# A change to a kernel

A Trainium2 kernel in Tile for eight cores. Each change is traced through the code before it is run; then its result is given, and at the end why.

## The inputs

From the reference program:

~~~python
kernel_name = 'mk_macaron_d1_jaxref_r8_2dfe1f'
_drawn_inputs = setup_float32
def setup_float32(seed: int=0):
    np.random.seed(seed)
    _w = jnp.asarray
    def _L0_attn_setup():
        import jax, jax.numpy as jnp
        import numpy as np
        HEADS = 16
        DIM_HEAD = 64
        SEG = 64
        THETA = 10000.0
        NEG_INF = -1e+30
        def _rotate_half(t):
            t2 = t.reshape(*t.shape[:-1], t.shape[-1] // 2, 2)
            return jnp.stack((-t2[..., 1], t2[..., 0]), axis=-1).reshape(t.shape)
        key = jax.random.key(0)
        ks = jax.random.split(key, 4)
        b, n, d = (2, 512, 128)
        dim_inner = HEADS * DIM_HEAD
        seq = jax.random.normal(ks[0], (b, n, d), dtype=jnp.float32)
        g_norm = jnp.ones((d,), dtype=jnp.float32)
        W_qkv = jax.random.normal(ks[1], (d, 3 * dim_inner), dtype=jnp.float32) * d ** (-0.5)
        W_out = jax.random.normal(ks[2], (dim_inner, d), dtype=jnp.float32) * dim_inner ** (-0.5)
        pm = jax.random.normal(ks[3], (2, HEADS, 16, DIM_HEAD), dtype=jnp.float32) * 0.02
        return {'seq': seq, 'g_norm': g_norm, 'W_qkv': W_qkv, 'W_out': W_out, 'pm': pm}
    _L0_attn_in = _L0_attn_setup()
    def _L0_ffn_setup():
        import jax, jax.numpy as jnp
        import numpy as np
        D_MODEL = 128
        N_EXPERTS = 8
        TOP_K = 2
        HIDDEN = 4 * D_MODEL
        key = jax.random.key(0)
        ks = jax.random.split(key, 6)
        B, S = (2, 256)
        x = jax.random.normal(ks[0], (B, S, D_MODEL), dtype=jnp.float32)
        shared_w1 = jax.random.normal(ks[1], (HIDDEN, D_MODEL), dtype=jnp.float32) * 0.02
        shared_w2 = jax.random.normal(ks[2], (D_MODEL, HIDDEN), dtype=jnp.float32) * 0.02
        experts_w1 = jax.random.normal(ks[3], (N_EXPERTS, HIDDEN, D_MODEL), dtype=jnp.float32) * 0.02
        experts_w2 = jax.random.normal(ks[4], (N_EXPERTS, D_MODEL, HIDDEN), dtype=jnp.float32) * 0.02
        gate_w = jax.random.normal(ks[5], (N_EXPERTS, D_MODEL), dtype=jnp.float32) * 0.02
        return {'x': x, 'shared_w1': shared_w1, 'shared_w2': shared_w2, 'experts_w1': experts_w1, 'experts_w2': experts_w2, 'gate_w': gate_w}
    _L0_ffn_in = _L0_ffn_setup()
    _d = {'L0_attn_seq': _L0_attn_in['seq'], 'L0_attn_g_norm': _L0_attn_in['g_norm'], 'L0_attn_W_qkv': _L0_attn_in['W_qkv'], 'L0_attn_W_out': _L0_attn_in['W_out'], 'L0_attn_pm': _L0_attn_in['pm'], 'L0_ffn_shared_w1': _L0_ffn_in['shared_w1'], 'L0_ffn_shared_w2': _L0_ffn_in['shared_w2'], 'L0_ffn_experts_w1': _L0_ffn_in['experts_w1'], 'L0_ffn_experts_w2': _L0_ffn_in['experts_w2'], 'L0_ffn_gate_w': _L0_ffn_in['gate_w']}
    _x0 = _d['L0_attn_seq']
    _d['L0_attn_seq'] = jax.random.normal(jax.random.fold_in(jax.random.key(0), 1), (8, 256, 128), dtype=_x0.dtype)
    del _x0
    return _d
def setup_float32(seed=0):
    import zlib
    import numpy as np
    out = dict(_drawn_inputs(seed))
    spreads = {'L0_attn_g_norm': (1.0, 0.2)}
    factors = {'L0_attn_pm': 31.897}
    for name, (base, spread) in spreads.items():
        noise = np.random.default_rng([zlib.crc32(name.encode()), seed]).standard_normal(out[name].shape)
        drawn = base * np.exp(spread * noise) if base else spread * noise
        out[name] = jnp.asarray(drawn.astype(out[name].dtype))
    for name, factor in factors.items():
        out[name] = (out[name] * factor).astype(out[name].dtype)
    return out
def setup_inputs():
    return {k: jnp.asarray(v).astype(jnp.bfloat16) for k, v in setup_float32(0).items()}
~~~

## The kernel

This version passes the check below.

~~~python
import numpy as np
import ml_dtypes
import concourse.bass as bass
import concourse.tile as tile
from concourse import mybir
BF = mybir.dt.bfloat16
F32 = mybir.dt.float32
AF = mybir.ActivationFunctionType
OP = mybir.AluOpType
AX = mybir.AxisListType
NEG = -1.0e30
BIG = 3.0e38
EPS_LN = 1e-5
EPS_RMS = float(np.finfo(np.float32).eps)
NWARM = 17
EPS_ATT = EPS_RMS * EPS_LN / (1.0 + EPS_RMS)
ALL = [list(range(8))]
def input_shard_spec():
    return {"L0_attn_seq": (("core_a", "core_b", "hbm"), None, None)}
def _consts():
    p = np.arange(128)
    c = p % 32
    t = np.arange(256)
    inv = 1.0 / (np.float32(10000.0) ** (np.arange(0, 64, 2, dtype=np.float32) / np.float32(64)))
    ang = t[None, :].astype(np.float32) * inv[c][:, None]
    cos, sin = np.cos(ang), np.sin(ang)
    i64 = np.arange(64)
    mask = np.where(i64[None, :] <= (p % 64)[:, None], 0.0, NEG)
    maskT = np.zeros((128, 64))
    maskT[64:] = np.where(i64[:, None] <= i64[None, :], 0.0, NEG)
    idd = np.concatenate([np.eye(64)] * 2)
    lsel = np.zeros((128, 4, 2, 64))
    psel = np.zeros((128, 2, 4, 16))
    dlt = np.zeros((128, 4))
    for seg in range(2):
        for h4 in range(4):
            for g in range(4):
                r = 32 * seg + h4 * 4 + g
                lsel[r, h4, seg] = -1.0
                psel[r, seg, h4] = -1.0
                dlt[r, g] = 1.0
    lsel[64:] = np.eye(64)[:, None, None, :]
    rt = np.zeros((128, 4, 64))
    rt[64:] = maskT[64:, None, :]
    hm = np.zeros((128, 8))
    sm = np.zeros((128, 2))
    for r in range(128):
        hm[r, r // 32] = 1.0
        hm[r, 4 + (r // 16) % 4] = 1.0
        sm[r, r // 64] = 1.0
    parts = [("ident", np.eye(128)), ("hm", hm), ("idd", idd), ("dlt", dlt), ("sm", sm), ("mask", mask), ("cos", cos), ("sin", sin),
             ("lsel", lsel.reshape(128, -1)), ("psel", psel.reshape(128, -1)), ("rt", rt.reshape(128, -1)), ("rt1", rt.reshape(128, -1))]
    off, o = {}, 0
    for n, a in parts:
        off[n] = (o, o + a.shape[1])
        o += a.shape[1]
    arr = np.concatenate([a for _, a in parts], axis=1).astype(ml_dtypes.bfloat16)
    return arr, off
def kernel(tc, ins, outs):
    nc = tc.nc
    with tc.tile_pool(name="w", bufs=1) as wp, tc.tile_pool(name="sb", bufs=1) as sb, \
            tc.tile_pool(name="wk", bufs=2) as wk:
        _body(nc, tc, ins, outs, wp, sb, wk)
def _body(nc, tc, ins, outs, wp, sb, wk):
    pp = tc.psum_pool(name="ps", bufs=1)
    ppool = pp.__enter__()
    ps = dict(n=0, h=[], y=[])
    def banks(h=None, y=None, hl="", yl=""):
        ps["h"], ps["y"] = h or ps["h"], y or ps["y"]
        ps["hl"], ps["yl"] = [int(c) for c in hl], [int(c) for c in yl]
    def bank(kind):
        if ps[kind + "l"]:
            return ps[kind + "l"].pop(0)
        ps[kind].append(ps[kind].pop(0))
        return ps[kind][-1]
    banks(hl="020020420420", yl="456" "6745" "67676767453")
    def ptile(shape, dt, b):
        ps["n"] += 1
        return ppool.tile(shape, dt, name=f"ps{ps['n']}", offset=2048 * b)
    def hps():
        return ptile([128, 2, 512], F32, bank("h"))
    def yps(shape=(128, 512), dt=F32):
        return ptile(list(shape), dt, bank("y"))
    arr, off = _consts()
    NA = off["hm"][1]
    cd = nc.inline_tensor(arr, name="kconst")
    xin = ins["L0_attn_seq"][0].rearrange("(c p) d -> p c d", p=128)
    xbf = sb.tile([128, 2, 128], BF, name="xbf")
    nc.sync.dma_start(out=xbf[:], in_=xin)
    warm = wp.tile([128, 256], BF, name="warm")
    nc.vector.memset(warm[:], 0.0)
    tiny = wp.tile([1, 8], F32, name="tiny")
    nc.scalar.activation(tiny[:, 0:1], warm[0:1, 0:1], AF.Silu)
    cst = wp.tile([128, arr.shape[1]], BF, name="cst")
    nc.scalar.dma_start(out=cst[:, 0:NA], in_=cd[:, 0:NA])
    def C(n, rows=slice(0, 128)):
        a, b = off[n]
        return cst[rows, a:b]
    ident = C("ident")
    gw = wp.tile([8, 128], BF, name="gw")
    nc.scalar.dma_start(out=gw[:], in_=ins["L0_ffn_gate_w"][:, :])
    gn = wp.tile([128, 1], BF, name="gn")
    nc.scalar.dma_start(out=gn[:], in_=ins["L0_attn_g_norm"].rearrange("(d o) -> d o", o=1))
    pmk = wp.tile([16, 1024], BF, name="pmk")
    nc.scalar.dma_start(out=pmk[:].rearrange("p (h d) -> p h d", d=64), in_=ins["L0_attn_pm"][0].rearrange("h p d -> p h d"))
    s1n = wp.tile([128, 4, 128], BF, name="s1n")
    nc.scalar.dma_start(out=s1n[:], in_=ins["L0_ffn_shared_w1"].rearrange("(p c) d -> p c d", c=4))
    s2n = wp.tile([128, 512], BF, name="s2n")
    nc.scalar.dma_start(out=s2n[:], in_=ins["L0_ffn_shared_w2"][:, :])
    w1T, w2T = [], []
    w1d = ins["L0_ffn_experts_w1"].rearrange("e h d -> (e h) d")
    w2d = ins["L0_ffn_experts_w2"].rearrange("e d h -> (e d) h")
    pmv = wp.tile([128, 4, 64], BF, name="pmv")
    def pm_loads():
        for s in range(2):
            nc.gpsimd.dma_start(out=pmv[64 * s:64 * s + 64], in_=ins["L0_attn_pm"][1].rearrange("(g h) p d -> (h p) g d", h=4))
    w1t, w2t = [], []
    for lo in range(0, 8, 2):
        w1t.append(wp.tile([128, 1, 1024], BF, name=f"w1_{lo}"))
        w2t.append(wp.tile([128, 4, 256], BF, name=f"w2_{lo}"))
        for r in range(2):
            w1T.append(lambda c, a=w1t[-1], r=r: a[:, 0, r * 512 + c * 128: r * 512 + c * 128 + 128])
            w2T.append(lambda c, b=w2t[-1], r=r: b[:, c, r * 128:(r + 1) * 128])
    for w, k in ((1, 0), (2, 0), (1, 1), (2, 1), (1, 2), (1, 3), (2, 2), (2, 3)):
        if w == 1:
            nc.sync.dma_start_transpose(out=w1t[k][:], in_=w1d[k * 1024:k * 1024 + 1024, :])
        else:
            nc.sync.dma_start_transpose(out=w2t[k][:], in_=w2d[k * 256:k * 256 + 256, :])
    sw1 = wp.tile([128, 4, 128], BF, name="sw1")
    sw2 = wp.tile([128, 4, 128], BF, name="sw2")
    w1T.append(lambda c: sw1[:, c, :])
    w2T.append(lambda c: sw2[:, c, :])
    wq = wp.tile([128, 3072], BF, name="wq")
    nc.sync.dma_start(out=wq[:, 0:2048], in_=ins["L0_attn_W_qkv"][:, 0:2048])
    nc.sync.dma_start(out=cst[:, NA:], in_=cd[:, NA:])
    nc.sync.dma_start(out=wq[:, 2048:3072], in_=ins["L0_attn_W_qkv"][:, 2048:3072])
    wo = wp.tile([128, 8, 128], BF, name="wo")
    nc.sync.dma_start(out=wo[:], in_=ins["L0_attn_W_out"].rearrange("(c p) d -> p c d", p=128))
    mhalf = wp.tile([128, 2], F32, name="mhalf")
    nc.gpsimd.memset(mhalf[:], -0.5)
    mv = wp.tile([128, 2, 8], F32, name="mv")
    nc.gpsimd.memset(mv[:], -BIG)
    lx = wp.tile([128, 2, 16], F32, name="lx")
    nc.gpsimd.memset(lx[:], -BIG)
    lsel, psel = C("lsel").rearrange("p (h j) -> p h j", j=128), C("psel")
    RT = [C(n).rearrange("p (g i) -> p g i", i=64) for n in ("rt", "rt1")]
    m2, vaug = [], []
    for T in range(2):
        c = wp.tile([128, 32], BF, name=f"m2_{T}")
        nc.gpsimd.memset(c[:], 0.0)
        m2.append(c)
        c = wp.tile([128, 16, 65], BF, name=f"vaug{T}")
        nc.gpsimd.memset(c[:, :, 64:65], 1.0)
        vaug.append(c)
    gwT = wp.tile([128, 8], BF, name="gwT")
    def ln_stats(xts, eps):
        n = len(xts)
        mvv = wk.tile([128, 2, 2], F32, name="bnag", tag="bnag")
        sts = []
        for xt in xts:
            st = wk.tile([128, 6], F32, name="bnst", tag="bnst")
            nc.vector.bn_stats(st[:], xt)
            sts.append(st)
        for i in range(n):
            nc.vector.bn_aggr(mvv[:, i], sts[i][:])
        rs = wk.tile([128, 2], F32, name="rs", tag="rs")
        nc.vector.tensor_scalar(mvv[:, 0:n, 1], mvv[:, 0:n, 1], scalar1=eps, scalar2=None, op0=OP.add)
        nc.gpsimd.tensor_tensor(rs[:, 0:n], mvv[:, 0:n, 1], mhalf[:, 0:n], OP.pow)
        return [(mvv[:, i], rs[:, i:i + 1]) for i in range(n)]
    def ln_xn(xt, mr):
        xn = wk.tile([128, 128], BF, name="xn", tag="xn")
        nc.vector.tensor_scalar(xn[:], xt, scalar1=mr[0][:, 0:1], scalar2=mr[1], op0=OP.subtract, op1=OP.mult)
        return xn
    def ln_tr(xn, big=False):
        if big:
            tp = hps()[:, 0, 0:64].bitcast(BF)
        else:
            tp = yps((128, 128), BF)[:]
        nc.tensor.transpose(tp, xn[:], ident)
        return tp
    def ln_evac(dst, tp, scale=None):
        if scale is None:
            nc.vector.tensor_copy(dst, tp)
        else:
            nc.vector.tensor_scalar(dst, tp, scalar1=scale, scalar2=None, op0=OP.mult)
    def gate_pe(xnTs):
        lp = yps()
        for i, x in enumerate(xnTs):
            nc.tensor.matmul(lp[:, i * 8:i * 8 + 8], x, gwT[:], start=True, stop=True, skip_group_check=True)
        return lp
    def gating(lp, Ts):
        n, t0 = len(Ts), Ts[0]
        L = lx[:, t0:t0 + n]
        nc.vector.tensor_copy(L[:, :, 0:8], lp[:, 0:8 * n].rearrange("p (n e) -> p n e", e=8))
        yield
        m8 = wk.tile([128, 2, 8], F32, name="m8", tag="m8")
        for i in range(n):
            nc.vector.max(m8[:, i], L[:, i, 0:8])
        d = wk.tile([128, 2], F32, name="gd", tag="gd")
        nc.gpsimd.tensor_tensor(d[:, 0:n], m8[:, 0:n, 0], m8[:, 0:n, 1], OP.subtract)
        w = wk.tile([128, 2, 8], F32, name="gw2", tag="gw2")
        for i in range(n):
            nc.gpsimd.tensor_scalar(w[:, i], L[:, i, 0:8], scalar1=m8[:, i, 0:1], scalar2=2.0, op0=OP.is_ge, op1=OP.mult)
        nc.gpsimd.tensor_scalar(w[:, 0:n], w[:, 0:n], scalar1=-1.0, scalar2=None, op0=OP.add)
        yield
        nc.vector.tensor_copy(mv[:, t0:t0 + n, 0:2], m8[:, 0:n, 0:2])
        yield
        L2 = wk.tile([128, 2, 16], F32, name="L2", tag="L2")
        for i in range(n):
            nc.vector.match_replace(out=L2[:, i], in_to_replace=mv[:, t0 + i], in_values=L[:, i], imm_value=BIG)
        q = wk.tile([128, 2, 8], F32, name="gq", tag="gq")
        nc.gpsimd.tensor_scalar(q[:, 0:n], L2[:, 0:n, 0:8], scalar1=1.0e38, scalar2=0.25, op0=OP.is_ge, op1=OP.mult)
        nc.gpsimd.tensor_tensor(w[:, 0:n], w[:, 0:n], q[:, 0:n], OP.mult)
        yield
        th = wk.tile([128, 2], F32, name="gp", tag="gp")
        nc.scalar.activation(th[:, 0:n], d[:, 0:n], AF.Tanh, scale=0.5)
        yield
        gt = wk.tile([128, 2, 8], F32, name="gt", tag="gt", bufs=3)
        for i in range(n):
            nc.vector.scalar_tensor_tensor(gt[:, i], w[:, i], th[:, i:i + 1], q[:, i], op0=OP.mult, op1=OP.add)
            gts[Ts[i]] = gt[:, i]
        yield
    def steps(g, n):
        for _ in range(n):
            next(g)
    GROUPS = [(0, 1), (2, 3), (8,), (4, 5), (6, 7)]
    def ffn_h(xnT, es, parts=1):
        n = 4 * len(es)
        hs = wk.tile([128, 8, 128], BF, name="hs", tag="hs", bufs=7)
        if parts == 1:
            hvs = [hps()[:].rearrange("p a (b t) -> p (a b) t", t=128)]
        else:
            b = bank("h")
            hvs = [ptile([128, 4, 128], F32, b + k)[:] for k in range(2)]
        m = n // parts
        for k, hv in enumerate(hvs):
            for i in range(m):
                j = k * m + i
                nc.tensor.matmul(hv[:, i, :], w1T[es[j // 4]](j % 4), xnT, start=True, stop=True)
            nc.scalar.activation(hs[:, k * m:k * m + m], hv[:, 0:m], AF.Silu)
        return hs
    def ffn_y(hs, es, gtf, src, acc, last=None, defer=None, accb=None):
        yp = yps()
        for k, e in enumerate(es):
            for c in range(4):
                nc.tensor.matmul(yp[:, k * 128:(k + 1) * 128], hs[:, k * 4 + c, :], w2T[e](c), start=(k == 0 and c == 0),
                                 stop=True, skip_group_check=True)
        def add(k, e):
            gt = gtf() if callable(gtf) else gtf
            y = yp[:, k * 128:(k + 1) * 128]
            if accb is not None and e % 2:
                if e == 1:
                    nc.vector.tensor_scalar(accb, y, scalar1=gt[:, e:e + 1], scalar2=None, op0=OP.mult)
                else:
                    nc.vector.scalar_tensor_tensor(accb, y, gt[:, e:e + 1], accb, op0=OP.mult, op1=OP.add)
                return
            if accb is not None and e == 8:
                nc.vector.scalar_tensor_tensor(acc, y, 0.5, acc, op0=OP.mult, op1=OP.add)
                nc.vector.tensor_tensor(last, acc, accb, OP.add)
                return
            o = last if (last is not None and e == es[-1]) else acc
            nc.vector.scalar_tensor_tensor(o, y, 0.5 if e == 8 else gt[:, e:e + 1], src if e == 0 else acc, op0=OP.mult, op1=OP.add)
        for k, e in enumerate(es):
            if defer is None:
                add(k, e)
            else:
                defer.append(lambda k=k, e=e: add(k, e))
    hmf = wp.tile([128, 8], F32, name="hmf")
    gnf = wp.tile([128, 1], F32, name="gnf")
    pk = wp.tile([128, 4, 2, 16], BF, name="pk")
    pkb = wp.tile([128, 8, 4, 16], BF, name="pkb")
    pmvb = wp.tile([128, 4, 4, 65], BF, name="pmvb")
    QK = [wp.tile([128, 4, 4, 2, 80], BF, name=f"QK{T}") for T in range(2)]
    pkv = pk[:].rearrange("p g e k -> p (g e) k")
    def consts0():
        pps = yps()
        for g in range(4):
            for e in range(2):
                nc.tensor.matmul(pps[:, (g * 2 + e) * 16:(g * 2 + e) * 16 + 16], pmk[:, g * 256 + e: (g + 1) * 256: 2],
                                 C("ident", slice(0, 16))[:, 0:16], start=True, stop=True)
        nc.vector.tensor_copy(pk[:].rearrange("p a b c -> p (a b c)"), pps[:, 0:128])
        nc.vector.tensor_copy(hmf[:], C("hm"))
    def consts1():
        pm_loads()
        for T in range(2):
            for s in range(2):
                nc.gpsimd.tensor_copy(QK[T][:, :, 2:4, s, 64:80], pk[:])
        for k in range(4):
            nc.gpsimd.tensor_copy(pmvb[:, k, :, 64], hmf[:, 4:8])
    def consts2():
        nc.vector.tensor_scalar(gnf[:], gn[:], scalar1=float((1.0 + EPS_RMS) ** -0.5), scalar2=None, op0=OP.mult)
        for h in range(4):
            nc.vector.tensor_scalar(pkb[:, :, h, :], pkv, scalar1=hmf[:, h:h + 1], scalar2=None, op0=OP.mult)
    def consts3(x, eng):
        eng.tensor_scalar(pmvb[:, :, x, 0:64], pmv[:], scalar1=hmf[:, 4 + x:5 + x], scalar2=None, op0=OP.mult)
    every = [sb.tile([128, 8, 128], BF, name=f"every{T}") for T in range(2)]
    o = outs[0].rearrange("r (c a b) d -> c r a (b d)", c=2, a=16)
    x3, x3b = ([sb.tile([128, 128], F32, name=f"x3{n}_{T}") for T in range(2)] for n in "ab")
    xfT = [sb.tile([128, 128], BF, name=f"xfT_{T}") for T in range(2)]
    yo = [sb.tile([128, 128], BF, name=f"yo{T}") for T in range(2)]
    xaT = [sb.tile([128, 128], BF, name=f"xaT{T}") for T in range(2)]
    x2 = [sb.tile([128, 128], F32, name=f"x2_{T}") for T in range(2)]
    st8 = [dict() for _ in range(2)]
    def qk_pe(T, u, split=False):
        if split:
            hvs = [yps()[:].rearrange("p (b t) -> p b t", t=128) for _ in range(2)]
        else:
            hp = hps()
            hvs = [hp[:, k].rearrange("p (b t) -> p b t", t=128) for k in range(2)]
        qs = wk.tile([128, 8, 128], BF, name="qs", tag="qs", bufs=3)
        st8[T]["qs", u] = qs
        for w in range(2):
            ra = wk.tile([128, 8, 128], BF, name=f"r{w}", tag=f"r{w}")
            st8[T]["r", u, w] = ra
        for k in range(2):
            g = 2 * u + k
            for j, (base, e) in enumerate(((0, 0), (0, 1), (1024, 0), (1024, 1))):
                nc.tensor.matmul(hvs[k][:, j, :], wq[:, base + g * 256 + e: base + (g + 1) * 256: 2], xaT[T][:], start=True, stop=True)
            if split:
                nc.scalar.copy(qs[:, 4 * k:4 * k + 4], hvs[k])
        if not split:
            nc.scalar.copy(qs[:], hp[:].rearrange("p a (b t) -> p (a b) t", t=128))
    def rope_mul(T, u, w, eng=None, part=(0, 8)):
        a, b = part
        cs = C(("cos", "sin")[w])[:, T * 128:(T + 1) * 128].unsqueeze(1).to_broadcast([128, b - a, 128])
        (eng or nc.vector).tensor_tensor(st8[T]["r", u, w][:, a:b], st8[T]["qs", u][:, a:b], cs, OP.mult)
    def rope_add(T, u, w, eng):
        dst = QK[T][:, 2 * u:2 * u + 2].rearrange("p g j s k -> p (g j) s k")[:, :, :, 0:64]
        a, b = (st8[T]["r", u, i][:].rearrange("p j (s k) -> p j s k", k=64) for i in range(2))
        eng.tensor_tensor(dst[:, w::2], a[:, w::2], b[:, 1 - w::2], OP.add if w else OP.subtract)
    def v_pe(T):
        for n in range(2):
            yp = yps()
            nc.tensor.matmul(yp[:], xaT[T][:], wq[:, 2048 + n * 512: 2048 + (n + 1) * 512], start=True, stop=True)
            nc.scalar.copy(vaug[T][:, 8 * n:8 * n + 8, 0:64], yp[:].rearrange("p (b d) -> p b d", d=64))
    def hd(pair, h4):
        return pair[h4 // 2][:, h4 % 2]
    def s_mask(T):
        pr = [hps(), hps()]
        st8[T]["s"] = pr
        for h4 in range(4):
            Sv = hd(pr, h4)[:, 0:320].rearrange("p (g k) -> p g k", k=80)
            nc.tensor.matmul(Sv[:, :, 0:64], ident, C("mask").unsqueeze(1).to_broadcast([128, 4, 64]), start=True, stop=True, skip_group_check=True)
    def s_main(T, u):
        pr = st8[T]["s"]
        for g in (2 * u, 2 * u + 1):
            for e in range(2):
                for h4 in range(4):
                    r = slice(32 * h4, 32 * h4 + 32)
                    Sv = hd(pr, h4)[:, 0:320].rearrange("p (g k) -> p g k", k=80)
                    for s in range(2):
                        nc.tensor.matmul(Sv[s * 64:s * 64 + 64, g, :], QK[T][r, g, e, s, 0:64], QK[T][r, g, 2 + e, s, :],
                                         start=False, stop=True, skip_group_check=True, tile_position=(32 * h4, 64 * s))
    def s_max(T, i):
        nc.vector.tensor_reduce(m2[T][:, 8 * i:8 * i + 8], st8[T]["s"][i][:, :, 0:320].rearrange("p a (g k) -> p a g k", k=80), AX.X, OP.max)
    def m_t(T):
        mt = yps()
        for s in range(2):
            nc.tensor.matmul(mt[32 * s:32 * s + 32, 0:64], m2[T][64 * s:64 * s + 64], C("idd")[64 * s:64 * s + 64], start=True, stop=True,
                             skip_group_check=True, tile_position=(64 * s, 32 * s))
        nc.vector.tensor_tensor(RT[T][0:64], mt[0:64, 0:64].unsqueeze(1).to_broadcast([64, 4, 64]),
                                C("dlt", slice(0, 64)).unsqueeze(2).to_broadcast([64, 4, 64]), OP.mult)
    def st_pk(T):
        avt = yps()
        st8[T]["ta"] = avt
        for g in range(4):
            for e in range(2):
                for s in range(2):
                    nc.tensor.matmul(avt[64 * s:64 * s + 64, g * 64:(g + 1) * 64], pkb[:, 2 * g + e].rearrange("p a b -> p (a b)"), QK[T][:, g, e, s, 0:64],
                                     start=(g == 0 and e == 0), stop=True, skip_group_check=True, tile_position=(0, 64 * s))
    def st_main(T, i):
        hp = hps()
        st8[T]["t", i] = hp
        for g in range(4):
            for e in range(2):
                for k in range(2):
                    r = slice(64 * i + 32 * k, 64 * i + 32 * k + 32)
                    for s in range(2):
                        nc.tensor.matmul(hp[s * 64:s * 64 + 64, k, g * 64:(g + 1) * 64], QK[T][r, g, 2 + e, s, 0:64], QK[T][r, g, e, s, 0:64],
                                         start=(g == 0 and e == 0), stop=True, skip_group_check=True, tile_position=(64 * i + 32 * k, 64 * s))
    def st_sub(T):
        nc.tensor.matmul(st8[T]["ta"][:, 0:256], psel, RT[T], start=False, stop=True, skip_group_check=True)
        for h4 in range(4):
            nc.tensor.matmul(st8[T]["t", h4 // 2][:, h4 % 2, 0:256], lsel[:, h4], RT[T], start=False, stop=True, skip_group_check=True)
    def exps(T):
        ex = wk.tile([128, 4, 256], BF, name="at", tag="at")
        apm = wk.tile([128, 256], BF, name="apm", tag="apm")
        nc.scalar.activation(apm[:], st8[T]["ta"][:, 0:256], AF.Exp, scale=0.125)
        for k in range(2):
            for i in range(2):
                nc.scalar.activation(ex[:, 2 * i:2 * i + 2, k * 128:k * 128 + 128], st8[T]["t", i][:, :, k * 128:k * 128 + 128], AF.Exp, scale=0.125)
        st8[T]["e"] = (ex, apm)
    def av_pe(T, i):
        ex, apm = st8[T]["e"]
        hp = hps()
        st8[T]["av", i] = hp
        for k in range(2):
            g = 2 * i + k
            for s in range(2):
                nc.tensor.matmul(hp[s * 64:s * 64 + 64, k, 0:260], apm[64 * s:64 * s + 64, g * 64:(g + 1) * 64],
                                 pmvb[64 * s:64 * s + 64, g].rearrange("p a b -> p (a b)"), start=True, stop=True,
                                 skip_group_check=True, tile_position=(64 * s, 64 * s))
        for k in range(2):
            g = 2 * i + k
            for h4 in range(4):
                for s in range(2):
                    nc.tensor.matmul(hp[s * 64:s * 64 + 64, k, h4 * 65:(h4 + 1) * 65], ex[s * 64:s * 64 + 64, h4, g * 64:(g + 1) * 64],
                                     vaug[T][s * 64:s * 64 + 64, 4 * g + h4, :], start=False, stop=True,
                                     skip_group_check=True, tile_position=(64 * s, 64 * s))
    def o_norm(T, gp):
        O = wk.tile([128, 8, 64], BF, name="O", tag="O", bufs=4)
        st8[T]["O", gp] = O
        v4 = st8[T]["av", gp][:, :, 0:260].rearrange("p a (h d) -> p a h d", d=65)
        rc = wk.tile([128, 2, 4], F32, name="rc", tag="rc")
        nc.vector.reciprocal(rc[:], v4[:, :, :, 64])
        nc.vector.tensor_tensor(O[:].rearrange("p (a h) d -> p a h d", h=4), v4[:, :, :, 0:64],
                                rc[:].unsqueeze(3).to_broadcast([128, 2, 4, 64]), OP.mult)
    def o_t(T, hf, eng=None):
        tp = yps((128, 4, 128), BF)
        ot = wk.tile([128, 4, 128], BF, name="ot", tag="ot", bufs=4)
        st8[T]["ot", hf] = ot
        Of = st8[T]["O", hf][:].rearrange("p g d -> p (g d)")
        for c in range(4):
            nc.tensor.transpose(tp[:, c, :], Of[:, c * 128:(c + 1) * 128], ident)
        if eng is None:
            nc.scalar.copy(ot[:], tp[:])
        else:
            eng.tensor_copy(ot[:], tp[:])
    def w_out(T, half):
        if half == 0:
            st8[T]["wp"] = yps()
        for c in range(4 * half, 4 * half + 4):
            nc.tensor.matmul(st8[T]["wp"][:, 0:128], st8[T]["ot", half][:, c % 4, :], wo[:, c, :], start=(c == 0), stop=(c == 7))
    def fill(n, w=256, dst=None, st=False):
        if dst is None:
            st = True
            dst = yps()[:, 0:w]
        for _ in range(n):
            nc.tensor.matmul(dst, warm[:, 0:128], warm[:, 0:w], start=st, stop=True, skip_group_check=True)
    E = mybir.EngineType
    gts = [None, None]
    x1 = [sb.tile([128, 128], F32, name=f"x1_{T}") for T in range(2)]
    xnT = [sb.tile([128, 128], BF, name=f"xnT_{T}") for T in range(2)]
    with tc.manual_schedule(engines={E.PE, E.Activation, E.DVE, E.Pool}):
        fill(16)
        mr = [ln_stats([xbf[:, T, :]], EPS_LN)[0] for T in range(2)]
        hq = [[], []]
        dfr = []
        def y1(T, k, defer=False):
            ffn_y(*hq[T][k], gts[T], xbf[:, T, :], x1[T][:], defer=dfr if defer else None)
        def h1(T, k):
            hq[T].append((ffn_h(xnT[T][:], GROUPS[k]), GROUPS[k]))
        gps = yps()
        nc.tensor.matmul(gps[:, 0:8], gw[:, :], C("ident", slice(0, 8))[:, 0:8], start=True, stop=True)
        xn = ln_xn(xbf[:, 0, :], mr[0])
        tp = ln_tr(xn, True)
        nc.vector.tensor_copy(gwT[:], gps[:, 0:8])
        ln_evac(xnT[0][:], tp)
        fill(4, 128)
        xn = ln_xn(xbf[:, 1, :], mr[1])
        h1(0, 0)
        ln_evac(xnT[1][:], ln_tr(xn, True))
        consts0()
        lps = gate_pe([xnT[T][:] for T in range(2)])
        ga = gating(lps, [0, 1])
        steps(ga, 3)
        h1(1, 0)
        swp = []
        for nat in (lambda c: s1n[:, c, :], lambda c: s2n[:, c::4]):
            tp = yps((128, 4, 128), BF)
            for c in range(4):
                nc.tensor.transpose(tp[:, c, :], nat(c), ident)
            swp.append(tp)
        nc.vector.tensor_copy(sw1[:], swp[0][:])
        steps(ga, 2)
        nc.vector.tensor_copy(sw2[:], swp[1][:])
        steps(ga, 1)
        h1(0, 1)
        h1(1, 1)
        y1(0, 0)
        h1(0, 2)
        y1(1, 0)
        h1(0, 3)
        y1(0, 1)
        consts1()
        consts2()
        h1(0, 4)
        h1(1, 2)
        y1(0, 2)
        y1(0, 3)
        h1(1, 3)
        y1(0, 4)
        mr0, = ln_stats([x1[0][:]], EPS_ATT)
        h1(1, 4)
        nc.scalar.activation(tiny[:, 1:2], hq[1][4][0][0:1, 7, 0:1], AF.Exp)
        y1(1, 1)
        y1(1, 2)
        xn0 = ln_xn(x1[0][:], mr0)
        dfr = []
        y1(1, 3, True)
        y1(1, 4, True)
        tp0 = ln_tr(xn0)
        dfr[0]()
        ln_evac(xaT[0][:], tp0, gnf[:, 0:1])
        for f in dfr[1:]:
            f()
        banks(hl="0042220" "4206" "20" "46" "0202020202", yl="67" "67" "2" "7" "6" "67" "4" "5" "6" "4" "7" "2" "4" "5" "6" "7" "4" "5" "6" "7" "4" "7" "5",
              h=[2, 0], y=[6, 7, 4, 5])
        mvv = wk.tile([128, 2, 2], F32, name="bnag", tag="bnag")
        st = wk.tile([128, 6], F32, name="bnst", tag="bnst")
        rs = wk.tile([128, 2], F32, name="rs", tag="rs")
        nc.vector.bn_stats(st[:], x1[1][:])
        qk_pe(0, 0, split=True)
        qk_pe(0, 1)
        v_pe(0)
        spare = ptile([128, 256], F32, 3)
        fill(2, dst=spare[:], st=True)
        s_mask(0)
        rope_mul(0, 0, 0, part=(0, 4))
        nc.vector.bn_aggr(mvv[:, 0], st[:])
        rope_mul(0, 0, 1, part=(0, 4))
        nc.vector.tensor_scalar(mvv[:, 0:1, 1], mvv[:, 0:1, 1], scalar1=EPS_ATT, scalar2=None, op0=OP.add)
        nc.gpsimd.tensor_tensor(rs[:, 0:1], mvv[:, 0:1, 1], mhalf[:, 0:1], OP.pow)
        rope_mul(0, 0, 0, part=(4, 8))
        rope_mul(0, 0, 1, part=(4, 8))
        xn1 = ln_xn(x1[1][:], (mvv[:, 0], rs[:, 0:1]))
        fill(2, dst=spare[:], st=True)
        tp1 = ln_tr(xn1)
        fill(3, dst=spare[:], st=True)
        nc.scalar.activation(xaT[1][:], tp1, AF.Copy, scale=gnf[:, 0:1])
        rope_add(0, 0, 0, nc.gpsimd)
        rope_add(0, 0, 1, nc.vector)
        qk_pe(1, 0)
        rope_mul(0, 1, 0)
        rope_mul(0, 1, 1)
        rope_mul(1, 0, 1, eng=nc.gpsimd)
        rope_add(0, 1, 0, nc.vector)
        rope_add(0, 1, 1, nc.vector)
        rope_mul(1, 0, 0)
        s_main(0, 0)
        fill(3, 192, dst=st8[0]["s"][0][:, 0, 320:512])
        s_main(0, 1)
        qk_pe(1, 1)
        st_pk(0)
        rope_add(1, 0, 0, nc.gpsimd)
        rope_add(1, 0, 1, nc.gpsimd)
        s_max(0, 0)
        s_max(0, 1)
        for k in range(4):
            consts3(k, nc.vector)
        st_main(0, 0)
        m_t(0)
        st_main(0, 1)
        st_sub(0)
        exps(0)
        rope_mul(1, 1, 0)
        rope_mul(1, 1, 1)
        rope_add(1, 1, 1, nc.vector)
        rope_add(1, 1, 0, nc.vector)
        v_pe(1)
        av_pe(0, 0)
        s_mask(1)
        s_main(1, 0)
        s_main(1, 1)
        o_norm(0, 0)
        av_pe(0, 1)
        s_max(1, 0)
        o_t(0, 0)
        o_norm(0, 1)
        s_max(1, 1)
        st_main(1, 0)
        st_pk(1)
        o_t(0, 1)
        w_out(0, 0)
        m_t(1)
        st_main(1, 1)
        w_out(0, 1)
        st_sub(1)
        nc.vector.tensor_tensor(x2[0][:], st8[0]["wp"][:, 0:128], x1[0][:], OP.add)
        exps(1)
        nc.scalar.activation(tiny[:, 2:3], st8[1]["e"][0][0:1, 3, 255:256], AF.Silu)
        mr0, = ln_stats([x2[0][:]], EPS_LN)
        xn0 = ln_xn(x2[0][:], mr0)
        ccm = tc.collective(replica_groups=ALL, shared_outs=[every[0][:], every[1][:]], sems=2)
        cc = ccm.__enter__()
        hq = [[], []]
        LATE = [(0, 1), (2, 3), (4, 5), (6, 7), (8,)]
        def h2(T, k, parts=1):
            hq[T].append((ffn_h(xfT[T][:], LATE[k], parts), LATE[k]))
        def y2(T, k, defer=None):
            ffn_y(*hq[T][k], lambda: gts[T], x2[T][:], x3[T][:], last=yo[T][:] if k == 4 else None, defer=defer, accb=x3b[T][:])
        dy = []
        def flush(n=100):
            for f in dy[:n]:
                f()
            del dy[:n]
        av_pe(1, 0)
        av_pe(1, 1)
        tp0 = ln_tr(xn0)
        ln_evac(xfT[0][:], tp0)
        o_norm(1, 0)
        h2(0, 0, 2)
        o_norm(1, 1)
        h2(0, 1)
        o_t(1, 0, nc.vector)
        o_t(1, 1, nc.vector)
        lp = gate_pe([xfT[0][:]])
        ga = gating(lp, [0])
        steps(ga, 3)
        h2(0, 2)
        w_out(1, 0)
        steps(ga, 2)
        w_out(1, 1)
        nc.vector.tensor_tensor(x2[1][:], st8[1]["wp"][:, 0:128], x1[1][:], OP.add)
        mr1, = ln_stats([x2[1][:]], EPS_LN)
        steps(ga, 1)
        h2(0, 3)
        y2(0, 0, dy)
        h2(0, 4)
        flush(2)
        xn1 = ln_xn(x2[1][:], mr1)
        y2(0, 1, dy)
        flush(1)
        y2(0, 2, dy)
        tp1 = ln_tr(xn1)
        ln_evac(xfT[1][:], tp1)
        y2(0, 3, dy)
        lp = gate_pe([xfT[1][:]])
        h2(1, 0, 2)
        ga = gating(lp, [1])
        for _ in range(4):
            steps(ga, 1)
            flush(1)
        steps(ga, 1)
        h2(1, 1)
        flush(1)
        steps(ga, 1)
        flush()
        y2(0, 4)
        inc0 = cc.remote_dma_broadcast_einops(every[0][:], yo[0][:], remote_sem=cc.sems[0], repeat="R (a b) f -> S (R a) b f", sizes=dict(a=16))
        h2(1, 2)
        y2(1, 0)
        h2(1, 3)
        y2(1, 1)
        h2(1, 4)
        y2(1, 2)
        y2(1, 3)
        y2(1, 4)
        inc1 = cc.remote_dma_broadcast_einops(every[1][:], yo[1][:], remote_sem=cc.sems[1], repeat="R (a b) f -> S (R a) b f", sizes=dict(a=16))
        cc.wait_inc(cc.sems[0], inc0, acquire=[every[0][:]])
        nc.sync.dma_start(out=o[0], in_=every[0][:].rearrange("q b f -> q (b f)"))
        cc.wait_inc(cc.sems[1], inc1, acquire=[every[1][:]])
        nc.sync.dma_start(out=o[1], in_=every[1][:].rearrange("q b f -> q (b f)"))
        ccm.__exit__(None, None, None)
        pp.__exit__(None, None, None)
~~~

## The check

Each version is built for the chip and then run in the instruction-level simulator with its race detector on. The run must end, and the outputs must be finite and agree with the reference within bounds. A version can fail by a data race, a semaphore race, a deadlock, NaN or inf, wrong values, a read of memory that it has not written, or a refusal by the build. The simulator fills memory that was never written with NaN and refuses most reads of bytes that still belong to an earlier tile. Tile gives a tile its slot at its first write; tiles of one tag take their slots in the order in which the code first writes them, while other ready work may be reordered; a deadlock over slots is found when the kernel is built.

## Change 1, to the kernel above

~~~diff
--- before.py
+++ after.py
@@ -291,8 +291,8 @@
         nc.vector.tensor_scalar(gnf[:], gn[:], scalar1=float((1.0 + EPS_RMS) ** -0.5), scalar2=None, op0=OP.mult)
         for h in range(4):
             nc.vector.tensor_scalar(pkb[:, :, h, :], pkv, scalar1=hmf[:, h:h + 1], scalar2=None, op0=OP.mult)
-    def consts3(x, eng):
-        eng.tensor_scalar(pmvb[:, :, x, 0:64], pmv[:], scalar1=hmf[:, 4 + x:5 + x], scalar2=None, op0=OP.mult)
+    def consts3(x):
+        nc.scalar.activation(pmvb[:, :, x, 0:64], pmv[:], AF.Copy, scale=hmf[:, 4 + x:5 + x])
     every = [sb.tile([128, 8, 128], BF, name=f"every{T}") for T in range(2)]
     o = outs[0].rearrange("r (c a b) d -> c r a (b d)", c=2, a=16)
     x3, x3b = ([sb.tile([128, 128], F32, name=f"x3{n}_{T}") for T in range(2)] for n in "ab")
@@ -494,12 +494,13 @@
         h1(1, 4)
         nc.scalar.activation(tiny[:, 1:2], hq[1][4][0][0:1, 7, 0:1], AF.Exp)
         y1(1, 1)
-        y1(1, 2)
+        dfr = []
+        y1(1, 2, True)
         xn0 = ln_xn(x1[0][:], mr0)
-        dfr = []
         y1(1, 3, True)
         y1(1, 4, True)
         tp0 = ln_tr(xn0)
+        consts3(0)
         dfr[0]()
         ln_evac(xaT[0][:], tp0, gnf[:, 0:1])
         for f in dfr[1:]:
@@ -524,10 +525,11 @@
         rope_mul(0, 0, 0, part=(4, 8))
         rope_mul(0, 0, 1, part=(4, 8))
         xn1 = ln_xn(x1[1][:], (mvv[:, 0], rs[:, 0:1]))
-        fill(2, dst=spare[:], st=True)
         tp1 = ln_tr(xn1)
         fill(3, dst=spare[:], st=True)
         nc.scalar.activation(xaT[1][:], tp1, AF.Copy, scale=gnf[:, 0:1])
+        consts3(1)
+        consts3(2)
         rope_add(0, 0, 0, nc.gpsimd)
         rope_add(0, 0, 1, nc.vector)
         qk_pe(1, 0)
@@ -536,18 +538,18 @@
         rope_mul(1, 0, 1, eng=nc.gpsimd)
         rope_add(0, 1, 0, nc.vector)
         rope_add(0, 1, 1, nc.vector)
-        rope_mul(1, 0, 0)
         s_main(0, 0)
         fill(3, 192, dst=st8[0]["s"][0][:, 0, 320:512])
         s_main(0, 1)
+        consts3(3)
         qk_pe(1, 1)
         st_pk(0)
+        fill(4, dst=st8[0]["ta"][:, 256:512])
+        s_max(0, 0)
+        s_max(0, 1)
+        rope_mul(1, 0, 0)
         rope_add(1, 0, 0, nc.gpsimd)
         rope_add(1, 0, 1, nc.gpsimd)
-        s_max(0, 0)
-        s_max(0, 1)
-        for k in range(4):
-            consts3(k, nc.vector)
         st_main(0, 0)
         m_t(0)
         st_main(0, 1)
~~~

### Trace

1. The diff, hunk by hunk.
 - Hunk 1: `consts3(x)` now runs on ScalarE: `activation(pmvb[:, :, x, 0:64], pmv[:], AF.Copy, scale=hmf[:, 4 + x:5 + x])`. It touches `pmvb`, `pmv` and `hmf`.
 - Hunk 2: `dfr = []` moves above `y1(1, 2, True)`, so that group's add is deferred. `consts3(0)` follows `ln_tr(xn0)`.
 - Hunk 3: one `fill(2, dst=spare[:], st=True)` goes; `consts3(1)` and `consts3(2)` are added after the `xaT[1]` activation.
 - Hunk 4: `rope_mul(1, 0, 0)` moves below both `s_max`; `consts3(3)` follows `s_main(0, 1)`; four fills write `ta[:, 256:512]`; the two `rope_add(1, 0, ...)` move below `s_max`; the old `consts3` loop goes.

2. Is the new `consts3` legal, and are its inputs written? Output and input are both `[128, 4, 64]` bf16 in SBUF, and the scale is an fp32 `[128, 1]` column. The Trainium skill's ScalarE page says an ACTIVATE takes per-partition pointer scales and SBUF operands, and that copy sits in every table set. `hmf` is written whole by `tensor_copy(hmf[:], C("hm"))` in `consts0`. `pmv` is written by `pm_loads` for s=0 (rows 0–63) and s=1 (rows 64–127), called in `consts1`. Both come before `consts3(0)`.

3. Is all of `pmvb` written before its first read? x=0 comes after `ln_tr(xn0)`, x=1 and 2 after `xaT[1]`, x=3 after `s_main(0, 1)`. Column 64 is written by `pmvb[:, k, :, 64]` for k=0..3 in `consts1`. The first reader is the PE in `av_pe(0, 0)`, below all of these. The hmf values are 0 or 1, so the product rounds to the same bf16 as before. No caller with the old second argument remains. The tracked dependency on `pmvb` carries the ordering from ScalarE to the PE.

4. Can ScalarE hang at `consts3(0)`, waiting on the Pool-queue DMA? `pm_loads` reads only DRAM inputs into a single-use tile, and was issued on Pool before. Nothing it needs comes after `consts3(0)` on ScalarE. No cycle.

5. Deferred adds. `y1` reads the variable `dfr` at call time, and the list is emptied before `y1(1, 2, True)`. GROUPS[2]=(8,) appends one closure, GROUPS[3] appends e=4,5, GROUPS[4] appends e=6,7: five in all. `dfr[0]()` is now e=8, and `dfr[1:]` runs 4,5,6,7. The accumulation order on `x1[1]` remains 0,1,2,3,8,4,5,6,7, and e=8 uses `acc` as its source. Each `add` closes over the `yp` of its own `ffn_y` call, so the right bank is read.

6. Does a longer-lived `yp` collide with a later bank user? The first y list is 4,5,6,6,7,4,5,6,7,6,7,6,7,6,7,4,5,3. The takers are: fill 4, `gps` 5, fill 6, `consts0` 6, gate 7, `swp` 4 and 5, then y1(0,0) 6, (1,0) 7, (0,1) 6, (0,2) 7, (0,3) 6, (0,4) 7, (1,1) 6, (1,2) 7, (1,3) 4, (1,4) 5, `tp0` 3. That is 18 for 18. So the e=8 product stays in bank 7 until `dfr[0]()`. The next user of bank 7 is the second tile of `qk_pe(0, 0, split=True)` from the new list "67", written after the whole `dfr` loop. Its matmul also needs `xaT[0]`, whose `ln_evac` follows `dfr[0]()` on VectorE. Closed.

7. `gts[1]` is read later by the adds of e=4,5,6,7. Tag `gt` has three buffers and the next gating comes in the second FFN, after `dfr` is drained. `hs` is read only by the undeferred matmuls, so its slots are unaffected.

8. The removed fill. `spare` in bank 3 still gets its first write from the earlier `fill(2, dst=spare[:], st=True)` and its last from `fill(3, ...)`. Nobody reads it. `qk_pe(1, 0)` takes banks 2–3 after that, as before. The fill's operand `warm` is constant, so no wait that guards other data leaves with it; `ln_tr(xn1)` waits for `xn1` itself.

9. The new fill into `ta`. The second y list gives: split 6,7; `v_pe(0)` 6,7; `tp1` 2; `st_pk(0)` 7. So `ta` is bank 7, shape [128, 512] fp32, and 256:512 is in bounds. Does `start=False` accumulate onto stale bits? In `st_pk`, g=0,e=0 issues `start=True` for s=0 (partitions 0–63) and s=1 (64–127). The skill's PSUM page says such a matmul clears the written bits of the whole bank over the quadrants it writes, so columns 256:512 are clear on all four quadrants. No other `st_pk` matmul sets those columns, since it reaches only column 255. The first fill overwrites with 0·0=0 and sets the bits; the other three add 0.

10. Does the fill damage columns 0:256? It has no start flag, so it clears nothing, and its output names only 256:511. `st_sub` then adds to 0:256 with the bits set by `st_pk`. `exps` reads only `[:, 0:256]`. As for row tiles in one bank, `pkb[:, 2 * g + e]` and `warm[:, 0:128]` both span 128 rows, so they are not different row tiles. The PE-to-ScalarE order on bank 7 comes from the tile dependency: `exps` follows the fill and `st_sub`.

11. Moved rope work and its slots. Tag `r0` has two buffers: A=(0,0), B=(0,1), C=(1,0), D=(1,1). First writes stay A,B,C,D: C is `rope_mul(1, 0, 0)`, now below `s_max`, and D is `rope_mul(1, 1, 0)` after `exps(0)`. C needs A's readers, `rope_add(0, 0, 0)` and `rope_add(0, 0, 1)`, which are earlier. D needs B's readers, `rope_add(0, 1, ...)`, also earlier. For `r1`, C is written by Pool's `rope_mul(1, 0, 1)` at its old place. `qs` has three buffers: the fourth tile, in `qk_pe(1, 1)`, takes the slot of (0,0), so (1,0) survives until its later read.

12. Do the moved `rope_add(1, 0, ...)` still read written data? Both products for (1,0) precede them: `r1` on Pool earlier, `r0` on VectorE one line above. They write `QK[1][:, 0:2]`, first read by `s_main(1, 0)` much later. Cross-engine chain: `s_max` (VectorE) needs `s_main(0, 1)` (PE); `rope_mul` follows; Pool waits for it; PE's `st_main(0, 0)` needs only `QK[0]` and banks 2–3 free, from the `qk_pe(1, 1)` copy on ScalarE. `consts3(3)` before that copy needs only long-finished inputs. Every wait points to an earlier line, so no cycle forms.

13. Weighing. Nothing found reaches a race, a hang or a changed value. The riskiest new access is the non-start fill into `ta[:, 256:512]`; it is closed by `start=(g == 0 and e == 0)` on both halves in `st_pk`. Next is the bank 7 product kept longer, closed by the `dfr` drain before the second `banks(...)`. The forecast is a pass.

Verdict before the run: it passes the check (chance of passing: 93 in 100).

### Result

The version passed the check.

## Why change 1 passed

A near version read memory that it had not written, or went out of bounds:

~~~text
concourse.bass_interp.WorkerFailure: Worker process crashed during simulation: 1 (exit code 1), 2 (exit code 1), 3 (exit code 1), 4 (exit code 1), 5 (exit code 1), 6 (exit code 1), 7 (exit code 1), 8 (exit code 1)
Worker 1 raised RuntimeError: Attempt to read data for sbuf tensor r0_587 (id: 101) accessed memory that's potentially conflicting with
- r0_526 (line 313, id: 94)
(The other workers' errors are in this exception's `raised`, and on stderr.)
~~~

From that version to this one:

~~~diff
--- before.py
+++ after.py
@@ -546,9 +546,9 @@
         st_pk(0)
         fill(4, dst=st8[0]["ta"][:, 256:512])
-        rope_add(1, 0, 0, nc.gpsimd)
-        rope_add(1, 0, 1, nc.gpsimd)
         s_max(0, 0)
         s_max(0, 1)
         rope_mul(1, 0, 0)
+        rope_add(1, 0, 0, nc.gpsimd)
+        rope_add(1, 0, 1, nc.gpsimd)
         st_main(0, 0)
         m_t(0)
~~~

The weak place is the moved `rope_mul(1, 0, 0)`. The tile behind it is made in `qk_pe(1, 0)` under tag `r0`, which has two buffers, and it takes its slot only at its first write, which is that `rope_mul`. Its readers are `rope_add(1, 0, 0, nc.gpsimd)`, which reads `a[:, 0::2]`, and `rope_add(1, 0, 1, nc.gpsimd)`, which reads `a[:, 1::2]`. In this version both stand after `rope_mul(1, 0, 0)`, so the product is there first.

The near version kept both `rope_add(1, 0, ...)` lines above `s_max(0, 0)`, while `rope_mul(1, 0, 0)` stood below `s_max(0, 1)`. The reads therefore came before the tile's first write. The message refuses a read of `r0_587` because those bytes may conflict with `r0_526`, an earlier tile of the same tag; likely `r0_526` is the (0,0) product, whose slot the third `r0` tile takes over. The first refused read is likely `rope_add(1, 0, 0, nc.gpsimd)`. The `r1` operand was safe in both versions, since `rope_mul(1, 0, 1, eng=nc.gpsimd)` stands earlier.

The rule, a read must follow the tile's first write in code order, comes from the stated check and the message.

On a chip. No chip run of this version is shown, and a pass in the simulator leaves that open.

The trace in hindsight. Step 12 decided it: "Both products for (1,0) precede them", with `r0` "one line above"; step 11 adds that the slot's earlier readers are done. Step 13 ranked the fill into `ta[:, 256:512]` as the riskiest access, but the near version carried that same fill and its message names only `r0` tiles.

Step 9 has "`tp1` 2; `st_pk(0)` 7"; recounted, the list "67" "67" "2" "7" gives 7, so it stands. The 18 banks of step 6 and the five closures of step 5 also recount.

Step 7 is false, without effect here, in "`hs` is read only by the undeferred matmuls": the Exp into `tiny[:, 1:2]` also reads an `hs` tile, `hq[1][4][0]`, at an unchanged line above the deferred adds. The pass settles, for the simulator, the fill in the accumulating bank and the longer-held bank 7.

To carry over. When a product's write is moved down past other work in a rotating tag, check that every reader of that tile moves below it too; a reader left above meets the slot while it still belongs to an earlier tile.
